# A change to a kernel

A Trainium2 kernel in raw Bass for eight cores. Each change is traced through the code before it is run; then its result is given, and at the end why.

## The inputs

The reference program's inputs, by name, type and shape, before any split over the cores:

~~~text
L0_attn_x: float32 [4, 1024, 128]
L0_attn_ln_w: float32 [128]
L0_attn_ln_b: float32 [128]
L0_attn_W_in: float32 [128, 512]
L0_attn_conv_w: float32 [256, 1, 4]
L0_attn_conv_b: float32 [256]
L0_attn_W_xproj: float32 [256, 136]
L0_attn_W_dt: float32 [8, 256]
L0_attn_b_dt: float32 [256]
L0_attn_A_log: float32 [256, 64]
L0_attn_D: float32 [256]
L0_attn_W_out: float32 [256, 128]
L0_ffn_wqkv: float32 [2, 128, 1536]
L0_ffn_q_scale: float32 [2, 64]
L0_ffn_k_scale: float32 [2, 64]
L0_ffn_wo: float32 [2, 512, 128]
L0_ffn_ln_g: float32 [2, 128]
L0_ffn_ln_b: float32 [2, 128]
L0_ffn_w1: float32 [2, 128, 682]
L0_ffn_b1: float32 [2, 682]
L0_ffn_w2: float32 [2, 341, 128]
L0_ffn_b2: float32 [2, 128]
L0_c: float32 [4, 128]
L0_wmod: float32 [128, 768]
~~~

## The kernel

This version passes the check below. Parts that the changes do not touch are left out, as marked.

~~~python
from contextlib import ExitStack
import numpy as np
import concourse.bass as bass
from concourse import mybir
F32 = mybir.dt.float32
BF16 = mybir.dt.bfloat16
ALU = mybir.AluOpType
ACT = mybir.ActivationFunctionType
AX = mybir.AxisListType.X
P = 128
BATCHES = 4
CORES = 8
PARTS = CORES // BATCHES
L = 1024
BANK = 512
NC2 = L // BANK
D = 128
HALVES = 2
DI = HALVES * P
NS = 64
TAPS = 4
RANK = D // 16
GRP = 32
NG = 2 * NS // GRP
LAYERS = 2
HEADS = 8
DH = 64
WIN = 64
# ... lines 29 to 32 left out
FROWS = [min(P, HID - P * f) for f in range(FB)]
OWN = 9 * WIN
REACH = LAYERS * (WIN + 2)
HALO = 4
LIVE = OWN + HALO
WARM = L - LIVE
OFF = L - OWN
LW = LIVE // NC2
KEPT = L - OWN
assert OWN - REACH + HALO >= KEPT and LIVE % NC2 == 0
AW = OWN + WIN
CW = AW // NC2
A0 = L - AW
# ... lines 46 to 51 left out
CCOLS = [(WIN - HALO, CW), (CW, AW)]
FCOLS = [(WIN, CW), (CW, AW)]
TILES = BANK // P
T_BLOCKS = 4
T_PAIRS = T_BLOCKS // 2
TURNED = T_BLOCKS * P
UPRIGHT = LIVE - TURNED
# ... lines 59 to 71 left out
SILU = "silu_and_others"
# ... lines 73 to 76 left out
class Steps:
    def __init__(self, eng, sem):
        self.eng, self.sem, self.k = eng, sem, 0
    def done(self, inst):
        inst.then_inc(self.sem, 1)
        self.k += 1
        return self.k
    def wait(self, k=None):
        self.eng.wait_ge(self.sem, self.k if k is None else k)
# ... lines 86 to 97 left out
WO_BANKS = (5, 4)
W2_BANKS = (3, 5)
# ... lines 100 to 103 left out
def adaln_block(nc, x, vecs, W_in, conv_w, W_xproj, W_dt, A_log, W_out, wqkv, wo, w1, w2, wmod,
# ... lines 105 to 107 left out
    with ExitStack() as ctx:
        def sb(name, shape, dt=F32):
            return ctx.enter_context(nc.sbuf_tensor(name, shape, dt))
        def sem(name):
            return ctx.enter_context(nc.semaphore(name))
        ps = ctx.enter_context(nc.psum_tensor("ps", [P, 8, BANK], F32))
        def banks(first, n=NC2, rows=slice(0, P)):
            return ps[rows, first:first + n, :].rearrange("p a b -> p (a b)")
        ident = sb("ident", [P, P])
        ident16 = sb("ident16", [P, P], BF16)
        centre = sb("centre", [P, P])
        mean_col = sb("mean_col", [P, 1])
        ln_var = sb("ln_var", [P, NC2, CWIN])
        rstd = sb("rstd", [P, NC2, CWIN])
        minus_half = sb("minus_half", [P, 1])
        xT = sb("xT", [P, L])
        hres = sb("hres", [P, L])
        hf = sb("hf", [P, AW])
        lnA = sb("lnA", [P, L])
# ... lines 127 to 132 stand in the diff
        vec_s = sb("vec_s", [P, sum(VECS.values())])
        at, col = {}, 0
        for name, width in VECS.items():
            at[name], col = vec_s[:, col:col + width], col + width
        qv = at["qk"].rearrange("p (l a) -> p l a", a=4)
        b1s = at["b1"].rearrange("p (l a f) -> p l a f", a=2, f=FB)
        epsv = sb("epsv", [P, 5])
        heads = sb("heads", [P, 2, GRP])
        unhead = sb("unhead", [P, P])
        mask = sb("mask", [P, 2, BANK], BF16)
        ARENA = 35700
        arena = sb("arena", [P, ARENA])
# ... lines 145 to 152 left out
        zs = carve3(HALVES, LIVE)
        zt = carve3(T_BLOCKS, DI)
        gated_t = carve3(T_BLOCKS, DI)
# ... lines 156 to 209 left out
        hs = carve(AW)
        fs = carve(AW)
        gbuf = carve3(FB, CW)
        abuf = carve3(FB, CW)
        qbd = carve(PAIRS * (NWIN + 1) * P).rearrange("p (a w n) -> p a w n", a=PAIRS, w=NWIN + 1)
        kT = carve3(PAIRS, AW)
        vtok = carve3(NWIN, INNER)
        oT = carve3(PAIRS, OWN)
        qcos = carve3(2, CW)
        qsin = carve3(2, CW)
        qsq = carve3(SQUARES, CW)
        ex, pT, pr = (carve3(2, BANK) for _ in range(3))
        nlog = carve(CW)
        ninv = carve(CW)
        nrest = carve(CW)
        nmax = carve3(2, PAIRS)
        qinv = carve3(NWIN + 1, PAIRS)
        ssum = carve3(2, PAIRS)
# ... lines 228 to 241 stand in the diff
        b_in = [sem(f"b_in{k}") for k in range(ROWS_B)]
        mod_loads = [(wmod_s, wmod), (ident[:], k_ident)]
        x_in = [s["x0_in"], s["x1_in"]]
        mamba_loads = [(w_in, W_in),
                       (convw, conv_w[0:P].rearrange("d o k -> o (d k)").broadcast_to([P, P * TAPS])),
                       (conv_cols, conv_w[P:DI].rearrange("d o k -> d (o k)")),
                       (A, A_log.rearrange("(m p) n -> p m n", p=P)),
# ... lines 249 to 261 left out
        def table(act, name):
            act.sem_inc(s["marks"], 1)
            act.preload_act_table_set(name)
        block = ctx.enter_context(nc.Block())
        @block.sync
        def _(sp):
            for ch in range(NC2):
                sp.dma_start(xT[:, ch * BANK:(ch + 1) * BANK], x[:, ch * BANK:(ch + 1) * BANK]).then_inc(x_in[ch], 16)
            for dst, src in mod_loads:
                sp.dma_start(dst, src).then_inc(s["mod_in"], 16)
            for dst, src in mamba_loads:
                sp.dma_start(dst, src).then_inc(s["mamba_in"], 16)
            for dst, src in layer_loads(0):
                sp.dma_start(dst, src).then_inc(weights_in[0], 16)
            sp.dma_start(heads[:], k_heads).then_inc(s["consts_in"], 16)
            def b_load(G):
                sp.dma_start(B_row[G % ROWS_B], b_rows[G:G + 1].broadcast_to([P, L])).then_inc(b_in[G % ROWS_B], 16)
            sp.wait_ge(s["bc_ok"], NC2)
            sp.dma_start(b_rows, bc[0:NS]).then_inc(s["b_out"], 16)
            sp.dma_start(c_rows, bc[NS:2 * NS, WARM:T0]).then_inc(s["c_out"], 16)
# ... lines 282 to 285 left out
            sp.dma_start(C_up, c_rows.unsqueeze(0).broadcast_to([P, NS, UPRIGHT])).then_inc(s["c_in"], 16)
            for G in range(2, ROWS_B):
                b_load(G)
            for G in range(ROWS_B, NS):
                sp.wait_ge(s["dbu_ok"], G - ROWS_B + 1)
                sp.wait_ge(s["dbp_ok"], HALVES * (G - ROWS_B + 1))
                b_load(G)
            sp.wait_ge(s["batch_ok"], NC2)
            for dst, src in layer_loads(1):
                sp.dma_start(dst, src).then_inc(weights_in[1], 16)
            for l in range(LAYERS):
                sp.wait_ge(s["v_ok"], ATILES * (l + 1) + 2)
                sp.dma_start(vtok[0:WIN, 1:NWIN:2, :], vtok[WIN:P, 0:NWIN - 1:2, :]).then_inc(s["v_moved"], 16)
                sp.dma_start(vtok[WIN:P, 1:NWIN:2, :], vtok[0:WIN, 2:NWIN:2, :]).then_inc(s["v_moved"], 16)
            for ch, (c0, c1) in enumerate(FCOLS):
                sp.wait_ge(s["end_ok"], ch + 1)
                sp.dma_start(out[:, c0 - WIN:c1 - WIN], xT[:, A0 + c0:A0 + c1]).then_inc(s["stored"], 16)
            sp.wait_ge(s["stored"], 16 * NC2)
        @block.tensor
        def _(pe):
# ... lines 306 to 315 left out
            def deviations(src, waits):
                for ch in range(NC2):
                    pe.wait_ge(*waits[ch])
                    x_ch = src(ch)
                    pe.matmul(ps[:, 4 + ch, 0:x_ch.shape[1]], centre[:], x_ch, start=True, stop=True)\
                        .then_inc(s["ln_dev"], 1)
            def ln_variances(q):
                for ch in range(NC2):
                    pe.wait_ge(s["ln_sq"], NC2 * q + ch + 1)
                    variances(6 + ch, lnB, ch * BANK, LN_WIDTHS[q]).then_inc(s["ln_var_ps"], 1)
            def ln_roots(q):
                for ch in range(NC2):
                    pe.wait_ge(s["ln_rstd"], NC2 * q + ch + 1)
                    on_all_rows(6 + ch, ch, LN_WIDTHS[q]).then_inc(s["ln_bc"], 1)
            def chunk(ap, ch, width=BANK, first=0):
                return ap[:, first + ch * width:first + (ch + 1) * width]
# ... lines 332 to 359 left out
            for ch in range(NC2):
                pe.wait_ge(s["xn_ok"], ch + 1)
                pe.matmul(ps[:, 2 + ch, :], w_in[:, P:DI], chunk(xn, ch, first=TAPS - 1), start=True, stop=True)\
                    .then_inc(s["xi_ps"], 1)
# ... lines 364 to 366 left out
            for ch in range(NC2):
# ... lines 368 to 370 left out
                mm.then_inc(s["xc_ps"], 1)
            pe.wait_ge(s["conv_ok"], 1)
            for m in range(HALVES):
                for k in (1, 0):
                    pe.wait_ge(s["u_ok"], HALVES - k)
# ... lines 376 to 384 left out
            pe.wait_ge(s["ln_kept"], NC2 * 2)
            for ch in range(NC2):
                bc_rows(ch)
            pe.wait_ge(s["ln_bc"], NC2 * 2)
            pe.wait_ge(s["xn_ok"], NC2)
# ... lines 390 to 393 left out
            mm.then_inc(s["z_ps"], 1)
# ... lines 395 to 398 left out
            mm.then_inc(s["z_ps"], 1)
# ... lines 400 to 404 left out
            mm.then_inc(s["ct_ps"], 1)
# ... lines 406 to 416 left out
            mm.then_inc(s["y_acc"], 1)
            def turn_pair(G, k):
                bank = ps[:, HT_BANK if G < NS - 1 or k == 0 else 6, :]
                pe.wait_ge(s["h_ok"], HALVES * (G + 1))
                if G or k:
                    if G < NS - 1 or k == 0:
                        pe.wait_ge(s["ht_ok"], T_PAIRS * G + k)
                for b in range(2):
                    for m in range(HALVES):
                        tokens = slice(UPRIGHT + (2 * k + b) * P, UPRIGHT + (2 * k + b + 1) * P)
                        mm = pe.transpose(bank[:, b * DI + m * P:b * DI + (m + 1) * P], hst[G % STATES][:, m, tokens],
                                          ident[:])
                mm.then_inc(s["ht_ps"], 1)
            def sum_pair(G, k):
                pe.wait_ge(s["ht_ok"], T_PAIRS * G + k + 1)
                pe.matmul(ps[:, k, :], ident[:], turned_C[(T_PAIRS * G + k) % TURNS], start=False, stop=False,
                          skip_group_check=True).then_inc(s["yt_acc"], 1)
            def sum_upright(G):
                pe.wait_ge(s["hc_ok"], G + 1)
                pe.wait_ge(s["dbu_ok"], min(G + 5, NS))
                pe.matmul(ps[:, UP_BANK, 0:HALVES * UPRIGHT], ident[:], up_C[G % 2].rearrange("p a n -> p (a n)"),
                          start=False, stop=False, skip_group_check=True).then_inc(s["y_up"], 1)
            for G in range(NS):
                turn_pair(G, 0)
                if G:
                    sum_pair(G - 1, 1)
                    sum_upright(G - 1)
                turn_pair(G, 1)
# ... lines 445 to 452 stand in the diff
                    for m in range(HALVES):
                        mm = pe.transpose(ps[:, 7 - 4 * k, m * DI + b * P:m * DI + (b + 1) * P],
                                          gated_t[:, 2 * k + b, m * P:(m + 1) * P], ident[:])
                mm.then_inc(s["back_ps"], 1)
            for ch in range(NC2):
                pe.wait_ge(s["gated"], ch + 1)
                if ch == 0:
# ... lines 460 to 466 stand in the diff
            ln_roots(2)
            def project(l, st):
                ch, j = st // BLOCKS, st % BLOCKS
                c0, c1 = CCOLS[ch]
                col = (j // PAIRS) * INNER + (j % PAIRS) * P
                if j == 0:
                    pe.wait_ge(s["hs_ok"], NC2 * l + ch + 1)
                pe.wait_ge(s["halves_ok"], STEPS * l + st + 1)
                pe.matmul(ps[:, st % 2, 0:c1 - c0], w_qkv[l][:, col:col + P], hs[:, c0:c1], start=True, stop=True)
                pe.matmul(ps[:, 2 + st % 2, 0:c1 - c0], w_rot[l][:, col:col + P], hs[:, c0:c1],
                          start=True, stop=True).then_inc(s["qk_ps"], 1)
            def values(l, t):
                n = ATILES * l + t
                pe.wait_ge(s["v_ok"], n + 1)
                pe.matmul(ps[:, 6 + n % 2, :], hs[:, t * P:(t + 1) * P], w_qkv[l][:, 2 * INNER:],
                          start=True, stop=True).then_inc(s["v_ps"], 1)
            def norms(l, st):
# ... lines 484 to 492 left out
            def query_norms(l, ch):
                pe.wait_ge(s["norm_min"], NC2 * l + ch + 1)
                c0 = CCOLS[ch][0]
                for w in range(max(ch * CWIN, 1), (ch + 1) * CWIN):
                    cols = slice(w * WIN - c0, (w + 1) * WIN - c0)
# ... lines 498 to 502 left out
            def inverse(l, f):
                ch, hp = f // PAIRS, f % PAIRS
                pe.wait_ge(s["norm_min"], NC2 * l + ch + 1)
                rows = slice(hp * GRP, (hp + 1) * GRP)
# ... lines 507 to 533 left out
            def weigh(l, w):
# ... lines 535 to 539 left out
                for hp in range(PAIRS):
                    for h in range(2):
                        head = slice(hp * P + h * DH, hp * P + (h + 1) * DH)
                        mm = pe.matmul(ps[h * DH:(h + 1) * DH, 4, hp * WIN:(hp + 1) * WIN], vtok[:, w, head],
                                       pT[:, n % 2, head], start=True, stop=True, skip_group_check=True)
                mm.then_inc(s["o_ps"], 1)
            def ffn(l, what, ch, f):
                K = NC2 * l + ch
                c0, c1 = FCOLS[ch]
                width = c1 - c0
                if what == "wo":
                    pe.wait_ge(s["o_ok"], NWIN * l + c1 // WIN)
                    if K and ch == 0:
                        pe.wait_ge(s["f_in"], K)
                    for hp in range(PAIRS):
                        mm = pe.matmul(ps[:, WO_BANKS[ch], 0:width], w_o[l][:, hp, :], oT[:, hp, c0 - WIN:c1 - WIN],
                                       start=(hp == 0), stop=(hp == PAIRS - 1))
                    mm.then_inc(s["wo_ps"], 1)
                if what == "dev":
                    pe.wait_ge(s["fs_ok"], K + 1)
                    if ch:
                        pe.wait_ge(s["f_in"], K)
                    pe.matmul(ps[:, 5, 0:width], centre[:], fs[:, c0:c1], start=True, stop=True).then_inc(s["f_dev"], 1)
                if what == "var":
                    pe.wait_ge(s["f_sq"], K + 1)
                    pe.wait_ge(s["f_kept"], K + 1)
                    variances(5, fsq, 0, width).then_inc(s["f_var"], 1)
                if what == "norm":
                    pe.wait_ge(s["f_rstd"], K + 1)
                    on_all_rows(5, ch, width).then_inc(s["f_bc"], 1)
                if what == "ag":
                    rows, o = FROWS[f], f * P
                    a_bank, g_bank = row_banks(ch, f, l == LAYERS - 1)
                    pe.wait_ge(s["f_in"], K + 1)
                    if f == 0 and K:
                        pe.wait_ge(s["f_out"], K + 1)
                    apart = row_banks(ch, 1, l == LAYERS - 1) != row_banks(ch, 0, l == LAYERS - 1)
                    before = f - 1 if apart else f
                    if before > 0:
                        pe.wait_ge(s["ff_ok"], FB * K + before)
                    pe.matmul(ps[0:rows, a_bank, 0:width], w_1[l][:, o:o + rows], fin[:, c0:c1], start=True, stop=True)
                    pe.matmul(ps[0:rows, g_bank, 0:width], w_1[l][:, HID + o:HID + o + rows], fin[:, c0:c1],
                              start=True, stop=True).then_inc(s["ag_ps"], 1)
                if what == "w2":
                    for k, rows in enumerate(FROWS):
                        pe.wait_ge(s["ff_ok"], FB * K + k + 1)
                        mm = pe.matmul(ps[:, W2_BANKS[ch], 0:width], w_2[l][0:rows, k, :], abuf[0:rows, k, 0:width],
                                       start=(k == 0), stop=(k == FB - 1))
                    mm.then_inc(s["w2_ps"], 1)
# ... lines 589 to 591 left out
            for l in range(LAYERS):
# ... lines 593 to 628 left out
        def _(act):
            own = Steps(act, s["act_step"])
            def ln_squares(q):
                width = LN_WIDTHS[q]
                for ch in range(NC2):
                    act.wait_ge(s["ln_dev"], NC2 * q + ch + 1)
                    act.activation(lnB[:, ch * BANK:ch * BANK + width], ps[:, 4 + ch, 0:width],
                                   ACT.Square).then_inc(s["ln_sq"], 1)
            def ln_eps(q):
                tiles = len(blocks_of(LN_WIDTHS[q]))
                for ch in range(NC2):
                    act.wait_ge(s["ln_var_ps"], NC2 * q + ch + 1)
                    act.activation(ln_var[:, ch, 0:tiles], ps[:, 6 + ch, 0:tiles], ACT.Identity, bias=epsv[:, 0:1]).then_inc(s["ln_eps"], 1)
# ... lines 642 to 644 left out
            act.activation(silu_c[:], at["c"], ACT.Silu).then_inc(s["silu_c"], 1)
# ... lines 646 to 650 left out
            act.copy(w_xT, ps[0:RANK, 0, 0:DI]).then_inc(s["wxt_ok"], 1)
            act.wait_ge(s["wstep_ps"], 1)
            act.copy(w_step.rearrange("p a n -> p (a n)"), ps[:, 1, 0:HALVES * DI]).then_inc(s["wstep_ok"], 1)
            for m, src, ready in ((1, u[:, 1, :], (s["conv_ok"], 1)), (0, banks(0), (s["xc_ps"], NC2))):
                act.wait_ge(*ready)
                act.activation(u[:, m, :], src, ACT.Silu, bias=at["conv_b"][:, m:m + 1]).then_inc(s["u_ok"], 1)
            act.wait_ge(s["mamba_in"], 16 * len(mamba_loads))
            table(act, EXP)
            own.done(act.activation(A, A, ACT.Exp))
            own.wait()
            act.mul(A, A, -1.0).then_inc(s["a_ok"], 1)
            for m in range(HALVES):
                act.wait_ge(s["dt_ps"], m + 1)
                act.activation(spY[:, m, :], banks(2 - 2 * m), ACT.Abs, bias=at["b_dt"][:, m:m + 1])\
                    .then_inc(s["sp_abs"], 1)
                act.wait_ge(s["sp_abs"], m + 1)
                act.activation(spY[:, m, :], spY[:, m, :], ACT.Exp, scale=-1.0).then_inc(s["sp_y"], 1)
                act.wait_ge(s["sp_y"], m + 1)
                act.activation(spT[:, m, :], spY[:, m, :], ACT.Identity, scale=-0.25, bias=epsv[:, 4:5])\
                    .then_inc(s["sp_t"], 1)
                act.activation(banks(2 - 2 * m), banks(2 - 2 * m), ACT.Relu, bias=at["b_dt"][:, m:m + 1])\
                    .then_inc(s["sp_relu"], 1)
            act.wait_ge(s["sp_y"], HALVES)
# ... lines 674 to 684 stand in the diff
                if G:
                    act.wait_ge(s["h_ok"], HALVES * (G - 1) + m + 1)
                act.activation(decay(m), steps[:, m, :], ACT.Exp, scale=A[:, m, G:G + 1]).then_inc(s["da_ok"], 1)
            def turned_outputs(G, k):
                n = T_PAIRS * G + k
                bank = ps[:, HT_BANK if G < NS - 1 or k == 0 else 6, :]
                act.wait_ge(s["ht_ps"], n + 1)
                if n >= TURNS:
                    act.wait_ge(s["yt_acc"], n - TURNS + 1)
# ... lines 694 to 696 left out
                o.then_inc(s["ht_ok"], 1)
            act.wait_ge(s["sp_ok"], HALVES)
            act.wait_ge(s["zs_ok"], 2)
            act.wait_ge(s["ct_ok"], 1)
            table(act, EXP)
            act.wait_ge(s["a_ok"], 1)
            for m in range(HALVES):
                act.wait_ge(s["tail_ok"], m + 1)
                decays(0, m)
            decays(1, 0)
            for G in range(1, NS):
                decays(G, 1)
                turned_outputs(G - 1, 0)
# ... lines 710 to 719 stand in the diff
            act.copy(zs[:, :, UPRIGHT:UPRIGHT + 2 * P], ps[:, 7, :].rearrange("p (a n) -> p a n", a=HALVES))\
                .then_inc(s["gated"], 1)
            ln_squares(2)
            ln_eps(2)
            def squares(l, st):
                n = STEPS * l + st
                act.wait_ge(s["qk_ps"], n + 1)
# ... lines 727 to 730 left out
            def value_copy(l, t):
                n = ATILES * l + t
                act.wait_ge(s["v_ps"], n + 1)
                act.copy(vtok[:, 2 * t, :], ps[:, 6 + n % 2, :]).then_inc(s["v_ok"], 1)
# ... lines 735 to 746 left out
            def exps(l, w):
# ... lines 748 to 750 left out
                for hp in range(PAIRS):
                    cols = slice(hp * P, (hp + 1) * P)
# ... lines 753 to 755 left out
            def turned(l, w):
# ... lines 757 to 759 left out
                act.copy(pT[:, n % 2, :], ps[:, 2 + n % 2, :]).then_inc(s["pt_ok"], 1)
            def ffn(l, what, ch, f):
                K = NC2 * l + ch
                width = FCOLS[ch][1] - FCOLS[ch][0]
                if what == "dev":
                    act.wait_ge(s["f_dev"], K + 1)
                    act.activation(fsq[:, 0:width], ps[:, 5, 0:width], ACT.Square).then_inc(s["f_sq"], 1)
                if what == "var":
                    act.wait_ge(s["f_var"], K + 1)
                    tiles = len(blocks_of(width))
                    act.activation(ln_var[:, ch, 0:tiles], ps[:, 5, 0:tiles], ACT.Identity, bias=epsv[:, 0:1]).then_inc(s["f_eps"], 1)
                if what == "ag":
                    rows = FROWS[f]
                    act.wait_ge(s["ag_ps"], FB * K + f + 1)
                    if f == 0 and K:
                        act.wait_ge(s["ff_ok"], FB * K)
                    act.activation(gbuf[0:rows, f, 0:width], ps[0:rows, row_banks(ch, f, l == LAYERS - 1)[1], 0:width],
                                   ACT.Gelu, bias=b1s[0:rows, l, 1, f:f + 1]).then_inc(s["g_ok"], 1)
# ... lines 778 to 821 left out
        def _(dve):
            own = Steps(dve, s["vec_step"])
            def ln_cols(q, ch):
                return slice(ch * BANK, ch * BANK + LN_WIDTHS[q])
            def ln_keep(q):
                width = LN_WIDTHS[q]
                for ch in range(NC2):
                    dve.wait_ge(s["ln_sq"], NC2 * q + ch + 1)
                    dve.tensor_copy(lnA[:, ln_cols(q, ch)], ps[:, 4 + ch, 0:width]).then_inc(s["ln_kept"], 1)
            def ln_end(q, dst, scale, shift, inc, off=0, chunks=range(NC2)):
                n = LN_WIDTHS[q]
                for ch in chunks:
                    cols = ln_cols(q, ch)
                    dve.wait_ge(s["ln_kept"], NC2 * q + ch + 1)
                    dve.wait_ge(s["ln_bc"], NC2 * q + ch + 1)
                    own.done(dve.tensor_tensor(lnA[:, cols], lnA[:, cols], ps[:, 6 + ch, 0:n], ALU.mult))
                    own.wait()
                    part = dst[:, ch * n:(ch + 1) * n]
                    if ch == 0 and off:
                        own.done(dve.tensor_scalar(part, lnA[:, cols], scale, shift, ALU.mult, ALU.add))
                        own.wait()
                        dve.tensor_scalar(part[:, 0:off], part[:, 0:off], at["flag"], None, ALU.mult).then_inc(s[inc], 1)
                    else:
                        dve.tensor_scalar(part, lnA[:, cols], scale, shift, ALU.mult, ALU.add).then_inc(s[inc], 1)
# ... lines 846 to 851 left out
            dve.memset(epsv[:, 4:5], 1.0 / 3.0)
            dve.memset(xn[:, 0:TAPS - 1], 0.0).then_inc(s["consts_ok"], 1)
            ln_keep(0)
            dve.wait_ge(s["mod_ps"], 1)
            dve.tensor_copy(mod[:], ps[:, 0, 0:6]).then_inc(s["mod_sb"], 1)
            dve.wait_ge(s["mod_sb"], 1)
            for j in range(2):
# ... lines 859 to 864 stand in the diff
                own.done(dve.tensor_scalar(gtmp[:, j, 0:1], g, -1.0, None, ALU.mult))
                own.wait()
                own.done(dve.tensor_tensor(gtmp[:, j, 0:1], gtmp[:, j, 0:1], g, ALU.max))
                own.done(dve.tensor_scalar(gtmp[:, j, 1:2], g, 0.0, 2.0, ALU.is_ge, ALU.mult))
# ... lines 869 to 877 stand in the diff
                dve.tensor_tensor(w_taps[:, k, :], w_in[:, 0:P], cw[:, k, :], ALU.mult)
            for m in range(HALVES):
                own.done(dve.tensor_scalar(diagD[:, m, :], ident[:], at["D"][:, m:m + 1], None, ALU.mult))
            own.wait()
            dve.sem_inc(s["prep_ok"], 1)
            dve.tensor_copy(ident16[:], ident[:]).then_inc(s["ident16_ok"], 1)
            ln_keep(1)
            ln_end(1, xn[:, TAPS - 1:], at["ln_w"], at["ln_b"], "xn_ok", off=OFF)
            conv, xi = u[:, 1, :], banks(2)
            dve.wait_ge(s["xi_ps"], NC2)
            own.done(dve.tensor_scalar(conv, xi, conv_cols[:, TAPS - 1:TAPS], None, ALU.mult))
            for k in range(1, TAPS):
                own.wait()
                last = dve.scalar_tensor_tensor(conv[:, k:], xi[:, 0:L - k], conv_cols[:, TAPS - 1 - k:TAPS - k],
                                                conv[:, k:], ALU.mult, ALU.add)
                if k < TAPS - 1:
                    own.done(last)
                else:
                    last.then_inc(s["conv_ok"], 1)
            def series(m):
# ... lines 898 to 900 left out
                own.wait()
                own.done(dve.scalar_tensor_tensor(t, t, -0.5, y, ALU.add, ALU.mult))
                own.wait()
                own.done(dve.scalar_tensor_tensor(t, t, 1.0, y, ALU.add, ALU.mult))
            def step_sizes(m):
# ... lines 906 to 908 left out
                own.wait()
# ... lines 910 to 913 left out
                own.wait()
                dve.sem_inc(s["up_free"], 1)
            def tails(m):
                last = WARM - 1
                dve.memset(steps[:, m, last:WARM], 0.0)
                dve.tensor_tensor_scan(steps[:, m, last - 1::-1], epsv[:, 1:2].broadcast_to([P, last]),
                                       delta_w[:, m, last:0:-1], 0.0, ALU.mult, ALU.add).then_inc(s["tail_ok"], 1)
            def step_inputs(m):
                for d, first, last in ((delta_w[:, m, :], 0, WARM), (steps[:, m, WARM:OFF], WARM, OFF)):
                    dve.scalar_tensor_tensor(du[:, m, first:last], d, at["flag"], u[:, m, first:last], ALU.mult, ALU.mult)
                dve.tensor_tensor(du[:, m, OFF:], steps[:, m, OFF:], u[:, m, OFF:], ALU.mult).then_inc(s["du_ok"], 1)
            series(0)
            for ch in range(NC2):
                dve.wait_ge(s["bc_ps"], ch + 1)
                dve.tensor_copy(bc[:, ch * BANK:(ch + 1) * BANK], ps[:, 4 + ch, :]).then_inc(s["bc_ok"], 1)
# ... lines 929 to 936 left out
            own.wait()
            def early(G):
                dve.wait_ge(b_in[G % ROWS_B], 16 * (G // ROWS_B + 1))
                if G == 2:
                    dve.wait_ge(s["y_acc"], 1)
                if G > 4:
                    dve.wait_ge(s["y_up"], G - 4)
                row = B_row[G % ROWS_B][:, 0:EARLY].unsqueeze(1).broadcast_to([P, HALVES, EARLY])
                dve.tensor_tensor(dBu[G % 3][:, :, 0:EARLY], du_ps, row, ALU.mult).then_inc(s["dbu_ok"], 1)
            def reduce(G, m):
                dve.wait_ge(s["dbu_ok"], G + 1)
                dve.wait_ge(s["dbp_ok"], HALVES * G + m + 1)
                dve.wait_ge(s["da_ok"], HALVES * G + m + 1)
                warm = dBu[G % 3][:, m, 0:WARM]
                return own.done(dve.scalar_tensor_tensor(warm, decay(m)[:, 0:WARM], 1.0, warm, ALU.mult, ALU.mult,
                                                         accum_out=start[:, G % 2, m:m + 1]))
            def scan(G, m, summed):
                own.wait(summed)
                if G >= STATES:
                    dve.wait_ge(s["ht_ps"], T_PAIRS * (G - STATES + 1))
                    dve.wait_ge(s["hc_ok"], G - STATES + 1)
                dve.tensor_tensor_scan(hst[G % STATES][:, m, :], decay(m)[:, WARM:], dBu[G % 3][:, m, WARM:],
                                       start[:, G % 2, m:m + 1], ALU.mult, ALU.add).then_inc(s["h_ok"], 1)
            for G in range(2):
                early(G)
            for G in range(NS):
                summed = reduce(G, 0)
                if G + 2 < NS:
                    early(G + 2)
                scan(G, 0, summed)
# ... lines 967 to 977 stand in the diff
            dve.wait_ge(s["back_ps"], 2)
            dve.wait_ge(s["gated"], 1)
            dve.tensor_copy(zs[:, :, UPRIGHT + 2 * P:], ps[:, 3, :].rearrange("p (a n) -> p a n", a=HALVES))\
                .then_inc(s["gated"], 1)
# ... lines 982 to 987 stand in the diff
            dve.sem_inc(s["halves_ok"], 2)
# ... lines 989 to 999 stand in the diff
                ch, j = st // BLOCKS, st % BLOCKS
                n = STEPS * l + st
                t = 2 * (j // PAIRS)
                c0, c1 = CCOLS[ch]
                if st == 0:
                    dve.wait_ge(weights_ok[l], N_SCALED)
# ... lines 1006 to 1009 left out
                dve.tensor_tensor(qcos[:, st % 2, 0:c1 - c0], ps[:, st % 2, 0:c1 - c0], tables[l][:, t, c0:c1], ALU.mult)
                dve.tensor_tensor(qsin[:, st % 2, 0:c1 - c0], ps[:, 2 + st % 2, 0:c1 - c0], tables[l][:, t + 1, c0:c1],
                                  ALU.mult).then_inc(s["halves_ok"], 1)
            def norm_piece(l, ch, k):
# ... lines 1014 to 1018 left out
                if k == 1:
                    own.wait()
                    own.done(dve.tensor_tensor(t, t, y, ALU.mult))
                if k == 2:
                    own.wait()
                    own.done(dve.scalar_tensor_tensor(y, t, -3.0, y, ALU.add, ALU.mult))
                if k == 3:
                    own.wait()
                    dve.tensor_scalar(y, y, -0.5, 1e12, ALU.mult, ALU.min).then_inc(s["norm_min"], 1)
            def second_head(l, st):
                ch, j = st // BLOCKS, st % BLOCKS
                q0, (c0, c1) = FCOLS[ch][0], CCOLS[ch]
                rows, win = slice(DH, P), "p (w i) -> p w i"
                dve.wait_ge(s["qbd_ok"], 1)
                dve.wait_ge(s["halves_ok"], STEPS * l + st + 3)
                dve.tensor_tensor(qbd[rows, j, q0 // WIN:c1 // WIN, WIN:],
                                  qcos[rows, st % 2, q0 - c0:c1 - c0].rearrange(win, i=WIN),
                                  qsin[rows, st % 2, q0 - c0:c1 - c0].rearrange(win, i=WIN), ALU.add).then_inc(s["q_ok"], 1)
# ... lines 1037 to 1041 left out
            def scaled(l, f):
                ch, hp = f // PAIRS, f % PAIRS
                c0, c1 = CCOLS[ch]
# ... lines 1045 to 1047 left out
                dve.tensor_tensor(kk, kk, ps[:, 6 + f % 2, 0:c1 - c0], ALU.mult).then_inc(s["k_ok"], 1)
            def row_max(l, w):
# ... lines 1050 to 1054 left out
                own.wait()
                dve.tensor_tensor(m, m, qinv[:, w + 1, :], ALU.mult).then_inc(s["max_ok"], 1)
            def row_sum(l, w):
                n = NWIN * l + w
                dve.wait_ge(s["exp_ok"], n + 3)
                dve.tensor_reduce(ssum[:, n % 2, :], ex[:, n % 2, :].rearrange("p (a j) -> p a j", j=P),
                                  AX, ALU.add).then_inc(s["sum_ok"], 1)
# ... lines 1062 to 1066 left out
            def head_out(l, w):
                dve.wait_ge(s["o_ps"], NWIN * l + w + 3)
                dve.tensor_copy(oT[:, :, w * WIN:(w + 1) * WIN],
                                ps[:, 4, 0:PAIRS * WIN].rearrange("p (a i) -> p a i", i=WIN)).then_inc(s["o_ok"], 1)
            def ffn(l, what, ch, f):
                K = NC2 * l + ch
                c0, c1 = FCOLS[ch]
# ... lines 1074 to 1084 stand in the diff
                if what == "norm":
                    dve.wait_ge(s["f_kept"], K + 1)
# ... lines 1087 to 1095 stand in the diff
                    dve.wait_ge(s["g_ok"], FB * K + f + 1)
                    if f == 0 and K:
                        dve.wait_ge(s["w2_ps"], K)
                    dve.scalar_tensor_tensor(abuf[0:rows, f, 0:width],
                                             ps[0:rows, row_banks(ch, f, l == LAYERS - 1)[0], 0:width],
                                             b1s[0:rows, l, 0, f:f + 1], gbuf[0:rows, f, 0:width], ALU.add, ALU.mult)\
# ... lines 1102 to 1119 stand in the diff
                        scaled(l, f)
                    if st < STEPS:
                        halves(l, st)
                    if 0 < (st - 1) % BLOCKS + 1 <= PAIRS and st:
                        second_head(l, st - 1)
                    for k in DVE_NORM_AT.get(st, ()):
                        norm_piece(l, 0, k)
# ... lines 1127 to 1156 left out
        def _(pool):
            def layer_norm(q):
                tiles = len(blocks_of(LN_WIDTHS[q]))
                for ch in range(NC2):
                    pool.wait_ge(s["ln_eps"], NC2 * q + ch + 1)
                    pool.tensor_tensor(rstd[:, ch, 0:tiles], ln_var[:, ch, 0:tiles],
                                       minus_half[:, 0:1].broadcast_to([P, tiles]), ALU.pow)\
                        .then_inc(s["ln_rstd"], 1)
            pool.memset(minus_half[:], -0.5).then_inc(s["pool_step"], 1)
            pool.wait_ge(s["pool_step"], 1)
# ... lines 1167 to 1170 left out
                layer_norm(q)
            pool.wait_ge(weights_in[0], 16 * N_LOADS)
            pool.wait_ge(s["xn_ok"], NC2)
            for a in range(2):
                pool.tensor_copy(head_halves(w_rot[0])[:, :, a, :], head_halves(w_qkv[0])[:, :, 1 - a, :])\
                    .then_inc(weights_ok[0], 1)
            for t in range(4):
# ... lines 1178 to 1183 stand in the diff
                    if G >= 3:
                        pool.wait_ge(s["h_ok"], HALVES * (G - 3) + m + 1)
                    pool.tensor_tensor(dBu[G % 3][:, m, EARLY:], du[:, m, EARLY:], B_row[G % ROWS_B][:, EARLY:], ALU.mult)\
                        .then_inc(s["dbp_ok"], 1)
            def upright_outputs(G):
                pool.wait_ge(s["h_ok"], HALVES * (G + 1))
                if G >= 2:
                    pool.wait_ge(s["y_up"], G - 1)
                row = C_up[:, G, :].unsqueeze(1).broadcast_to([P, HALVES, UPRIGHT])
                pool.tensor_tensor(up_C[G % 2], hst[G % STATES][:, :, 0:UPRIGHT], row, ALU.mult).then_inc(s["hc_ok"], 1)
# ... lines 1194 to 1196 left out
            pool.wait_ge(s["y_acc"], 1)
# ... lines 1198 to 1203 left out
            pool.wait_ge(s["hc_ok"], NS)
# ... lines 1205 to 1209 left out
            def raw(l, st):
                ch, j = st // BLOCKS, st % BLOCKS
                hp, n = j % PAIRS, STEPS * l + st
                c0, c1 = CCOLS[ch]
# ... lines 1214 to 1217 left out
                else:
                    q0, rows, win = FCOLS[ch][0], slice(0, DH), "p (w i) -> p w i"
# ... lines 1220 to 1224 left out
            def probs(l, w):
# ... lines 1226 to 1228 left out
                pool.tensor_tensor(pr[:, n % 2, :].rearrange("p (a j) -> p a j", j=P),
                                   ex[:, n % 2, :].rearrange("p (a j) -> p a j", j=P),
                                   srec[:, n % 2, :].unsqueeze(2).broadcast_to([P, PAIRS, P]),
                                   ALU.mult).then_inc(s["prob_ok"], 1)
            def ffn(l, what, ch, f):
                K = NC2 * l + ch
                width = FCOLS[ch][1] - FCOLS[ch][0]
                if what == "var":
                    tiles = len(blocks_of(width))
                    pool.wait_ge(s["f_eps"], K + 1)
                    pool.tensor_tensor(rstd[:, ch, 0:tiles], ln_var[:, ch, 0:tiles],
                                       minus_half[:, 0:1].broadcast_to([P, tiles]), ALU.pow)\
                        .then_inc(s["f_rstd"], 1)
# ... lines 1242 to 1269 left out
        for f, rows in enumerate(FROWS):
# ... lines 1271 to 1276 left out
def constants(part):
    ident = np.eye(P, dtype=np.float32)
# ... lines 1279 to 1287 left out
    own = np.where(j <= i, np.float32(0), no)
# ... lines 1289 to 1315 left out
    for core in range(CORES):
# ... lines 1317 to 1330 left out
    for core in range(CORES):
# ... lines 1332 to 1338 left out
~~~

## The check

Each version is built for the chip and then run in the instruction-level simulator with its race detector on. The run must end, and the outputs must be finite and agree with the reference within bounds. A version can fail by a data race, a semaphore race, a deadlock, NaN or inf, wrong values, a read of memory that it has not written, or a refusal by the build. The simulator fills memory that was never written with NaN and refuses most reads of bytes that still belong to an earlier tile.

## Change 1, to the kernel above

~~~diff
--- before.py
+++ after.py
@@ -127,6 +127,7 @@
         lnB = sb("lnB", [P, L])
         fin = sb("fin", [P, AW])
         mod = sb("mod", [P, 6])
+        early_mod = sb("early_mod", [P, 2])
         gate = sb("gate", [P, 2])
         gtmp = sb("gtmp", [P, 2, 2])
         silu_c = sb("silu_c", [P, 1])
@@ -228,14 +229,14 @@
         srec = carve3(2, PAIRS)
         fdev, fsq = lnB[:, 0:CW], lnB[:, BANK:BANK + CW]
         names = """consts_in centre_in x0_in x1_in vecs_in warm_up mod_in mamba_in attn_in silu_c mod_ps mod_sb consts_ok prep_ok a_ok
-            ln_dev ln_sq ln_var_ps ln_eps ln_rstd ln_bc ln_kept hres_ok xn_ok xi_ps conv_ok xc_ps z_ps u_ok zs_ok
+            ln_dev ln_sq ln_var_ps ln_eps ln_rstd ln_bc ln_kept hres_ok gate_ok xn_ok xi_ps conv_ok xc_ps z_ps u_ok zs_ok
             wxt_ps wxt_ok wstep_ps wstep_ok bc_ps bc_ok b_out c_out c_in dt_ps sp_abs sp_y sp_t sp_relu sp_ok du_ok up_free up_acc
-            ct_ps ct_ok dbu_ok dbp_ok tail_ok da_ok h_ok hc_ok y_acc ht_ps ht_ok yt_acc y_up silu_z gated gated_t back_ps gated_up
+            ct_ps ct_ok dbu_ok dbp_ok tail_ok da_ok h_ok hc_ok y_acc ht_ps ht_ok yt_acc y_up gated gated_t back_ps gated_up
             mix_ps x1_ok batch_ok
             ident16_ok qbd_ok w0_in w1_in w0_ok w1_ok hs_ok v_ps v_ok v_moved qk_ps sq_ok ss_ps halves_ok raw_ok
             norm_log norm_exp norm_min inv_ps qcol_ps q_ok k_ok
             sim_ps max_ok exp_ok sum_ok rsum_ok prob_ok pt_ps pt_ok o_ps o_ok wo_ps attn_ok fs_ok
-            f_dev f_sq f_kept f_var f_eps f_rstd f_bc f_norm f_in ag_ps g_ok ff_ok w2_ps f_out
+            f_dev f_sq f_kept f_var f_eps f_rstd f_bc f_norm f_in rest_sum rest_ok ag_ps g_ok ff_ok w2_ps f_out
             end_ok stored
             vec_step act_step pool_step marks""".split()
         s = {n: sem(n) for n in names}
@@ -445,8 +446,7 @@
                 sum_pair(G, 0)
             sum_pair(NS - 1, 1)
             sum_upright(NS - 1)
-            for ch in range(NC2):
-                pe.matmul(ps[:, 4 + ch, 0:LW], ident[:], chunk(hres, ch, LW, WARM), start=True, stop=False)
+            pe.wait_ge(s["h_ok"], HALVES * NS)
             for k in range(T_PAIRS):
                 pe.wait_ge(s["gated_t"], k + 1)
                 for b in range(2):
@@ -460,7 +460,7 @@
                     pe.wait_ge(s["gated_up"], 1)
                 for m in range(HALVES):
                     mm = pe.matmul(ps[:, 4 + ch, 0:LW], w_out[:, m, :], chunk(zs[:, m, :], ch, LW),
-                                   start=False, stop=(m == HALVES - 1))
+                                   start=(m == 0), stop=(m == HALVES - 1))
                 mm.then_inc(s["mix_ps"], 1)
             deviations(lambda ch: chunk(xT, ch, CW, A0), [(s["x1_ok"], ch + 1) for ch in range(NC2)])
             ln_variances(2)
@@ -674,11 +674,12 @@
             table(act, LOG)
             for m in range(HALVES):
                 act.activation(spL[:, m, :], spY[:, m, :], ACT.Ln, bias=epsv[:, 1:2]).then_inc(s["sp_ok"], 1)
+            table(act, SILU)
             act.wait_ge(s["z_ps"], 1)
-            act.copy(zt.rearrange("p a n -> p (a n)"), banks(6)).then_inc(s["zs_ok"], 1)
+            act.activation(zt.rearrange("p a n -> p (a n)"), banks(6), ACT.Silu).then_inc(s["zs_ok"], 1)
             act.wait_ge(s["z_ps"], 2)
-            act.copy(zs[:, :, 0:UPRIGHT], ps[:, 4, 0:HALVES * UPRIGHT].rearrange("p (a n) -> p a n", a=HALVES))\
-                .then_inc(s["zs_ok"], 1)
+            act.activation(zs[:, :, 0:UPRIGHT], ps[:, 4, 0:HALVES * UPRIGHT].rearrange("p (a n) -> p a n", a=HALVES),
+                           ACT.Silu).then_inc(s["zs_ok"], 1)
             act.wait_ge(s["ct_ps"], 1)
             act.copy(C_cols.rearrange("p a n -> p (a n)"), ps[:, 5, 0:T_BLOCKS * NS]).then_inc(s["ct_ok"], 1)
             def decays(G, m):
@@ -710,10 +711,6 @@
                 if G + 1 < NS:
                     decays(G + 1, 0)
                 turned_outputs(G - 1, 1)
-            table(act, SILU)
-            act.activation(zt.rearrange("p a n -> p (a n)"), zt.rearrange("p a n -> p (a n)"), ACT.Silu)\
-                .then_inc(s["silu_z"], 1)
-            act.activation(zs[:, :, 0:UPRIGHT], zs[:, :, 0:UPRIGHT], ACT.Silu).then_inc(s["silu_z"], 1)
             for k in range(T_PAIRS):
                 turned_outputs(NS - 1, k)
             act.wait_ge(s["back_ps"], 1)
@@ -859,6 +856,8 @@
                 one = mod[:, 1 + 3 * j:2 + 3 * j]
                 own.done(dve.tensor_scalar(one, one, 1.0, None, ALU.add))
             own.wait()
+            for j in range(2):
+                dve.tensor_scalar(early_mod[:, j:j + 1], mod[:, 3 + j:4 + j], at["flag"], None, ALU.mult)
             ln_end(0, hres, mod[:, 1:2], mod[:, 0:1], "hres_ok")
             for j in range(2):
                 g = mod[:, 2 + 3 * j:3 + 3 * j]
@@ -869,9 +868,9 @@
                 own.wait()
                 own.done(dve.tensor_scalar(gtmp[:, j, 0:1], gtmp[:, j, 0:1], 0.25, None, ALU.max))
                 own.wait()
-                own.done(dve.scalar_tensor_tensor(gate[:, j:j + 1], gtmp[:, j, 1:2], -1.0, gtmp[:, j, 0:1],
-                                                  ALU.add, ALU.mult))
-            own.wait()
+                dve.scalar_tensor_tensor(gate[:, j:j + 1], gtmp[:, j, 1:2], -1.0, gtmp[:, j, 0:1],
+                                         ALU.add, ALU.mult).then_inc(s["gate_ok"], 1)
+            dve.wait_ge(s["gate_ok"], 2)
             dve.wait_ge(s["mamba_in"], 16 * len(mamba_loads))
             cw = convw.rearrange("p (d k) -> p k d", k=TAPS)
             for k in range(TAPS):
@@ -967,11 +966,11 @@
                 summed = reduce(G, 1)
                 scan(G, 1, summed)
             for k in range(T_PAIRS):
-                dve.wait_ge(s["silu_z"], 1)
+                dve.wait_ge(s["zs_ok"], 1)
                 dve.wait_ge(s["yt_acc"], T_PAIRS * (NS - 1) + k + 1)
                 dve.tensor_tensor(gated_t[:, pair_of(k), :].rearrange("p a n -> p (a n)"), ps[:, k, :],
                                   zt[:, pair_of(k), :].rearrange("p a n -> p (a n)"), ALU.mult).then_inc(s["gated_t"], 1)
-            dve.wait_ge(s["silu_z"], 2)
+            dve.wait_ge(s["zs_ok"], 2)
             dve.wait_ge(s["y_up"], NS)
             dve.tensor_tensor(zs[:, :, 0:UPRIGHT], ps[:, UP_BANK, 0:HALVES * UPRIGHT].rearrange("p (a n) -> p a n", a=HALVES),
                               zs[:, :, 0:UPRIGHT], ALU.mult).then_inc(s["gated_up"], 1)
@@ -982,6 +981,7 @@
             for ch in range(NC2):
                 cols = slice(WARM + ch * LW, WARM + (ch + 1) * LW)
                 dve.wait_ge(s["mix_ps"], ch + 1)
+                dve.wait_ge(s["pool_step"], 3)
                 dve.scalar_tensor_tensor(xT[:, cols], ps[:, 4 + ch, 0:LW], gate[:, 0:1], xT[:, cols],
                                          ALU.mult, ALU.add).then_inc(s["x1_ok"], 1)
             ln_keep(2)
@@ -989,11 +989,28 @@
             for name in ("k_ok", "f_out", "o_ok"):
                 dve.sem_inc(s[name], 1)
             dve.memset(hs[DH:P, 0:1], 0.0)
-            def shift(ch):
-                c0, c1 = ch * CW, (ch + 1) * CW
-                dve.tensor_copy(hs[0:DH, c0:c1], hf[0:DH, c0:c1])
-                c0 = max(c0, 1)
-                dve.tensor_copy(hs[DH:P, c0:c1], hf[DH:P, c0 - 1:c1 - 1]).then_inc(s["hs_ok"], 1)
+            dve.memset(fs[DH:P, 0:WIN + 1], 0.0)
+            def shifted(ch, make, dst, inc):
+                c0, c1 = ch
+                make(dst[0:DH, c0:c1], slice(0, DH), c0, c1)
+                last = min(c1, AW - 1)
+                make(dst[DH:P, c0 + 1:last + 1], slice(DH, P), c0, last).then_inc(s[inc], 1)
+            def block_norm(ch):
+                n, cols = CW, ln_cols(2, ch)
+                dve.wait_ge(s["ln_kept"], NC2 * 2 + ch + 1)
+                dve.wait_ge(s["ln_bc"], NC2 * 2 + ch + 1)
+                own.done(dve.tensor_tensor(lnA[:, cols], lnA[:, cols], ps[:, 6 + ch, 0:n], ALU.mult))
+                own.wait()
+                def scaled_norm(out, rows, a, b):
+                    at0 = ch * BANK - ch * CW
+                    if a < WIN:
+                        dve.tensor_scalar(out[:, 0:WIN - a], lnA[rows, at0 + a:at0 + WIN], early_mod[rows, 1:2],
+                                          early_mod[rows, 0:1], ALU.mult, ALU.add)
+                        out, a = out[:, WIN - a:], WIN
+                    return dve.tensor_scalar(out, lnA[rows, at0 + a:at0 + b], mod[rows, 4:5], mod[rows, 3:4],
+                                             ALU.mult, ALU.add)
+                shifted((ch * CW, (ch + 1) * CW), scaled_norm, hs, "hs_ok")
+                scaled_norm(hf[:, ch * CW:(ch + 1) * CW], slice(0, P), ch * CW, (ch + 1) * CW).then_inc(s["batch_ok"], 1)
             def second_heads(n):
                 return n // BLOCKS * PAIRS + min(n % BLOCKS, PAIRS) if n > 0 else 0
             def halves(l, st):
@@ -1074,11 +1091,10 @@
                 width = c1 - c0
                 if what == "wo":
                     dve.wait_ge(s["wo_ps"], K + 1)
-                    dve.tensor_tensor(hf[:, c0:c1], hf[:, c0:c1], ps[:, WO_BANKS[ch], 0:width], ALU.add).then_inc(s["attn_ok"], 1)
-                    dve.wait_ge(s["attn_ok"], K + 1)
-                    dve.tensor_copy(fs[0:DH, c0:c1], hf[0:DH, c0:c1])
-                    a, b = c0 + (ch > 0), min(c1 + 1, AW)
-                    dve.tensor_copy(fs[DH:P, a:b], hf[DH:P, a - 1:b - 1]).then_inc(s["fs_ok"], 1)
+                    def attended(out, rows, a, b):
+                        return dve.tensor_tensor(out, hf[rows, a:b], ps[rows, WO_BANKS[ch], a - c0:b - c0], ALU.add)
+                    shifted((c0, c1), attended, fs, "fs_ok")
+                    attended(hf[:, c0:c1], slice(0, P), c0, c1).then_inc(s["attn_ok"], 1)
                 if what == "dev":
                     dve.wait_ge(s["f_sq"], K + 1)
                     dve.tensor_copy(fdev[:, 0:width], ps[:, 5, 0:width]).then_inc(s["f_kept"], 1)
@@ -1087,9 +1103,18 @@
                     dve.wait_ge(s["f_bc"], K + 1)
                     dve.tensor_tensor(fdev[:, 0:width], fdev[:, 0:width], ps[:, 5, 0:width], ALU.mult)\
                         .then_inc(s["f_norm"], 1)
+                    if l == LAYERS - 1:
+                        dve.wait_ge(s["attn_ok"], K + 1)
+                        rest = hf[:, c0:c1]
+                        dve.tensor_scalar(rest, rest, at["b2"][:, l:l + 1], gate[:, 1:2], ALU.add, ALU.mult)\
+                            .then_inc(s["rest_sum"], 1)
                     dve.wait_ge(s["f_norm"], K + 1)
                     dve.tensor_scalar(fin[:, c0:c1], fdev[:, 0:width], at["ln_g"][:, l:l + 1],
                                       at["ln_b2"][:, l:l + 1], ALU.mult, ALU.add).then_inc(s["f_in"], 1)
+                    if l == LAYERS - 1:
+                        dve.wait_ge(s["rest_sum"], ch + 1)
+                        own_cols = xT[:, A0 + c0:A0 + c1]
+                        dve.tensor_tensor(own_cols, own_cols, hf[:, c0:c1], ALU.add).then_inc(s["rest_ok"], 1)
                 if what == "ag":
                     rows = FROWS[f]
                     dve.wait_ge(s["ag_ps"], FB * K + f + 1)
@@ -1102,18 +1127,20 @@
                         .then_inc(s["ff_ok"], 1)
                 if what == "w2":
                     dve.wait_ge(s["w2_ps"], K + 1)
-                    dve.scalar_tensor_tensor(hf[:, c0:c1], ps[:, W2_BANKS[ch], 0:width], at["b2"][:, l:l + 1], hf[:, c0:c1],
-                                             ALU.add, ALU.add).then_inc(s["f_out"], 1)
-                    dve.wait_ge(s["f_out"], K + 2)
+                    dve.wait_ge(s["attn_ok"], K + 1)
                     if l < LAYERS - 1:
-                        shift(ch)
+                        def layer_out(out, rows, a, b):
+                            return dve.scalar_tensor_tensor(out, ps[rows, W2_BANKS[ch], a - c0:b - c0],
+                                                            at["b2"][rows, l:l + 1], hf[rows, a:b], ALU.add, ALU.add)
+                        shifted((c0, c1), layer_out, hs, "hs_ok")
+                        layer_out(hf[:, c0:c1], slice(0, P), c0, c1).then_inc(s["f_out"], 1)
                     else:
-                        dve.scalar_tensor_tensor(xT[:, A0 + c0:A0 + c1], hf[:, c0:c1], gate[:, 1:2],
+                        dve.wait_ge(s["rest_ok"], ch + 1)
+                        dve.scalar_tensor_tensor(xT[:, A0 + c0:A0 + c1], ps[:, W2_BANKS[ch], 0:width], gate[:, 1:2],
                                                  xT[:, A0 + c0:A0 + c1], ALU.mult, ALU.add).then_inc(s["end_ok"], 1)
             for ch in range(NC2):
-                ln_end(2, hf, mod[:, 4:5], mod[:, 3:4], "batch_ok", off=WIN, chunks=(ch,))
-                dve.wait_ge(s["batch_ok"], ch + 1)
-                shift(ch)
+                block_norm(ch)
+            dve.wait_ge(s["batch_ok"], NC2)
             for l in range(LAYERS):
                 for st in range(STEPS + 1):
                     for f in SCALED_AT.get(st, ()):
@@ -1178,6 +1205,12 @@
                 pool.tensor_tensor(tables[0][:, t, :], tables[0][:, t, :], qv[:, 0, t:t + 1].broadcast_to([P, AW]),
                                    ALU.mult).then_inc(weights_ok[0], 1)
             pool.wait_ge(weights_ok[0], N_SCALED)
+            pool.wait_ge(s["gate_ok"], 1)
+            pool.wait_ge(s["ln_dev"], NC2 * 2)
+            pool.tensor_tensor(hres[:, WARM:], hres[:, WARM:], gate[:, 0:1].broadcast_to([P, LIVE]), ALU.mult)\
+                .then_inc(s["pool_step"], 1)
+            pool.wait_ge(s["pool_step"], 2)
+            pool.tensor_tensor(xT[:, WARM:], xT[:, WARM:], hres[:, WARM:], ALU.add).then_inc(s["pool_step"], 1)
             def inject(G):
                 pool.wait_ge(b_in[G % ROWS_B], 16 * (G // ROWS_B + 1))
                 for m in range(HALVES):
~~~

### Trace

1. The hunks, in diff order.
 - `early_mod` [P, 2] is added in SBUF, 8 bytes per partition.
 - Semaphores: `gate_ok`, `rest_sum`, `rest_ok` are new; `silu_z` is gone.
 - PE: the two `hres` matmuls into banks 4 and 5 go, a wait on `h_ok` comes, and the `w_out` matmuls start their own group.
 - ACT: `zt` and `zs` are taken from PSUM with Silu, and the late Silu pass goes.
 - DVE: `early_mod` is written; `gate` increments `gate_ok`; waits move from `silu_z` to `zs_ok`; x1 waits for `pool_step` 3.
 - DVE: `shift` becomes `shifted` and `block_norm`, with a memset of `fs`.
 - DVE FFN: "wo", "norm" and "w2" are rewritten.
 - Pool: `hres` is scaled by the gate and added into `xT`.

2. Semaphores. The name list now holds about 126 entries, plus `ROWS_B`. The Trainium skill's overview gives 256 on the core, of which some are reserved, so this likely closes. No printed wait still names `silu_z`.

3. `early_mod`. Columns 0 and 1 are `mod[:, 3]` and `mod[:, 4]` times the flag, written after the `own.wait()` that covers the +1. `mod` depends on `at["c"]` through `silu_c`, and the flag lies in the same `vec_s`. The load lines are left out, but `mod_ps` already follows a read of `vec_s`. The reads come in `block_norm`, after many later `own.wait()`s.

4. Is the `hres` term lost? Before, x1 = xT + gate·(hres + mix). Pool now forms gate·hres and adds it to `xT`, and DVE adds gate·mix, so the algebra holds. Pool waits for `ln_dev` 4: deviations 0 gives 2 and deviations 1 on `hres` gives 4, so PE's reads of both are finished. `gate_ok` 1 means column 0 of the gate. `pool_step` goes 1 (memset), 2, 3, on the printed increments. DVE's `pool_step` 3 wait precedes its `xT` write, and PE reads `xT` after `x1_ok`. Pool had already waited for `xn_ok` 2, which DVE gives after the gates, so no cycle arises here.

5. PE mix group. `start=(m == 0)` clears the bits of bank 4 or 5, and m = 1 accumulates. The added `h_ok` 128 wait is already implied by `hc_ok` 64 in `sum_upright(63)`. This closes.

6. Silu. `zs_ok` counts 1 for `zt` and 2 for `zs`, and DVE waits for 1 and then 2. `table(act, SILU)` precedes both, and `table(act, EXP)` follows before the decays. The values equal those of the later pass.

7. `block_norm` and `shifted`. AW = 640, CW = 320.
 - ch 0 fills `hs[64:, 1:321]` from columns 0..319.
 - ch 1 has last = 639 and fills 321:640 from 320..638.
 - Column 0 is memset, so coverage is complete.
 - `lnA` offset for ch 1: 512 − 320 + 320 = 512, which is right.
 - Partition starts agree between inputs and outputs (0 or 64).
 - `hs_ok` and `batch_ok` get one increment per chunk.

8. Does `fs[64:, 64]` = 0 change values? It formerly held `hf[64:, 63]`. With flag 0 that was zero. With flag 1, column 64 lies inside the first `REACH` columns, which `KEPT` discards: 576 − 132 + 4 = 448. Finite and harmless.

9. "wo". `shifted((c0, c1), attended, fs, "fs_ok")` increments `fs_ok`, and only then does `attended(hf[:, c0:c1], ...)` read the same PSUM bank a third time. For ch 0 that bank is `WO_BANKS[0]` = 5. PE "dev" waits for `fs_ok` K + 1 and, at ch 0, for nothing else, then writes `ps[:, 5, 0:width]`. Inside these two functions nothing orders that write after DVE's last read. The PSUM page calls such an overlap a collision. PE's schedule between "wo" and "dev" (lines 593 to 628) is left out. Chunk 0's "wo" needs only `o_ok` 5, so other window work with its own waits on DVE may sit between the two. This race is therefore possible, not certain. For ch 1 the bank is 4 and "dev" writes 5, so no conflict arises.

10. "norm" in the last layer. `rest_sum` counts 1 and 2 by ch, and so does `rest_ok`. `hf` becomes (hf + b2)·gate and is added to `xT`; w2 then adds gate·ps. The algebra matches. The `attn_ok` waits use K + 1, and `attn_ok` counts once per K.

11. "w2" and `f_out`. The old code incremented `f_out` for every K. The new code does so only under `if l < LAYERS - 1:`, by `layer_out(hf[:, c0:c1], ...).then_inc(s["f_out"], 1)`. The else branch ends in `.then_inc(s["end_ok"], 1)`. What still waits on `f_out`? PE "ag", untouched: `if f == 0 and K: pe.wait_ge(s["f_out"], K + 1)`. The counts, with LAYERS = 2 and NC2 = 2:
 - Initial `dve.sem_inc` over `k_ok`, `f_out`, `o_ok`: `f_out` = 1.
 - K = 0: no wait; its w2 makes 2.
 - K = 1: waits for 2, met; its w2 makes 3.
 - K = 2 (l = 1, ch 0): waits for 3, met; its w2 increments only `end_ok`.
 - K = 3 (l = 1, ch 1): waits for 4, and the value stays at 3.

12. Could another increment supply the fourth? The old DVE wait `f_out` ≥ K + 2 at K = 3 asked for 5, which is the preset plus four w2 increments, so the passing code accounts for all of them with the printed lines. No added line increments `f_out` in the last layer. PE stops before the first "ag" matmul of K = 3; `ag_ps` never reaches that block, so ACT's Gelu, DVE's "ag" and the last "w2" never run. `end_ok` stays at 1, and SP waits for `end_ok` 2 for ever.

13. Does any earlier fault come for certain? In w2 of layer 0, `hs_ok` also precedes the last read of bank 3 or 5. PE's layer-1 `project` at st = 1 writes bank 3, but what is queued before it stands in lines left out; possible only. `hf` read by layer 1's `attended` follows many DVE waits on later own work.

14. Weighing. The missing `f_out` increment stops PE at K = 3 on every schedule. The bank 5 overlap of step 9 would come earlier, at K = 0, but rests on unseen schedule lines. The forecast is a hang in the last layer's second chunk, with a data race on bank 5 as the main alternative.

Verdict before the run: it deadlocks (chance of passing: 3 in 100).

### Result

The version failed with a data race.

~~~text
RaceCondition: Single-core race (core 0)
WRITE(hf) without proper synchronization with prior op READ(hf) which is DVE instruction #508, but this WRITE is only synchronized with DVE instructions through #506.
Prior Instruction I-5274 : DVE TensorTensor wait:S[wo_ps]>=1 out=[dt.float32@arena_set+7402:[[35700, 64], [1, 256]]] in=[dt.float32@hf_set+64:[[640, 64], [1, 256]], dt.float32@ps_set+2560:[[4096, 64], [1, 256]]] op=AluOpType.add 
Current Instruction I-5276 : DVE TensorTensor out=[dt.float32@hf_set+64:[[640, 128], [1, 256]]] in=[dt.float32@hf_set+64:[[640, 128], [1, 256]], dt.float32@ps_set+2560:[[4096, 128], [1, 256]]] op=AluOpType.add  update:S[attn_ok]++1
~~~

## Trying a fix

I-5276, the in-place `attended(hf[:, c0:c1], ...)` of "wo", writes all 128 partitions of `hf` from column 64. I-5274, DVE instruction #508, is the lower-half read made by `shifted` in the same columns. I-5276 is synchronized only through #506, because the change issues it without a wait. `ps_set+2560` is bank 5, hence ch 0. The repair must wait for `fs_ok` K + 1, whose increment follows both reads. `layer_out` has the same slip: `hs_ok` must reach K + 3. Both pieces also announce before the third PSUM read, so PE "dev" needs `attn_ok`, and layer 1's `project` needs `f_out`. Step 11's missing `f_out` in the last layer needs an increment after `end_ok`. Waits keep the fused reads and early announcements.

~~~diff
--- before.py
+++ after.py
@@ -472,4 +472,6 @@
                 if j == 0:
                     pe.wait_ge(s["hs_ok"], NC2 * l + ch + 1)
+                    if l:
+                        pe.wait_ge(s["f_out"], NC2 * l + ch)
                 pe.wait_ge(s["halves_ok"], STEPS * l + st + 1)
                 pe.matmul(ps[:, st % 2, 0:c1 - c0], w_qkv[l][:, col:col + P], hs[:, c0:c1], start=True, stop=True)
@@ -558,4 +560,5 @@
                 if what == "dev":
                     pe.wait_ge(s["fs_ok"], K + 1)
+                    pe.wait_ge(s["attn_ok"], K + 1)
                     if ch:
                         pe.wait_ge(s["f_in"], K)
@@ -1095,4 +1098,5 @@
                         return dve.tensor_tensor(out, hf[rows, a:b], ps[rows, WO_BANKS[ch], a - c0:b - c0], ALU.add)
                     shifted((c0, c1), attended, fs, "fs_ok")
+                    dve.wait_ge(s["fs_ok"], K + 1)
                     attended(hf[:, c0:c1], slice(0, P), c0, c1).then_inc(s["attn_ok"], 1)
                 if what == "dev":
@@ -1134,4 +1138,5 @@
                                                             at["b2"][rows, l:l + 1], hf[rows, a:b], ALU.add, ALU.add)
                         shifted((c0, c1), layer_out, hs, "hs_ok")
+                        dve.wait_ge(s["hs_ok"], NC2 * (l + 1) + ch + 1)
                         layer_out(hf[:, c0:c1], slice(0, P), c0, c1).then_inc(s["f_out"], 1)
                     else:
@@ -1139,4 +1144,6 @@
                         dve.scalar_tensor_tensor(xT[:, A0 + c0:A0 + c1], ps[:, W2_BANKS[ch], 0:width], gate[:, 1:2],
                                                  xT[:, A0 + c0:A0 + c1], ALU.mult, ALU.add).then_inc(s["end_ok"], 1)
+                        dve.wait_ge(s["end_ok"], ch + 1)
+                        dve.sem_inc(s["f_out"], 1)
             for ch in range(NC2):
                 block_norm(ch)
~~~

Each in-place `hf` write now follows its two readers, and PE follows the third PSUM read. The counts fit: `hs_ok` reaches 3 and 4 in layer 0's w2, and `f_out` runs 1, 2, 3, 4, 5, so K = 3 meets its wait for 4. Every new wait is on an increment queued just before it or on one whose PE matmuls stand earlier in PE's queue. The remaining risk is a further race or wrong values in the last layer, which the first run never reached. Chance of passing: 82 in 100.

The patched version passed the check.

The pass fits the `fs_ok` wait as a cure; the patched version was not run on a chip. No run tested a hunk alone. The tries' "keep the fused reads and early announcements" is half false: PE "dev" and layer 1's `project` now also wait for the last update. That overlap is given up, and further than the banks ask: at ch 1 "dev" writes bank 5 while the last update reads bank 4, and `project` waits at j = 0, although it first writes bank 3 at j = 1. That `project` "needs" `f_out` guesses at left-out lines 593 to 628.

## Why change 1 failed

The deciding rule is the checker's: an earlier DVE read must be ordered before a DVE overwrite by a wait or an explicit drain. Queue order is not accepted, and an increment between the two is not enough while DVE does not wait for it. Before the change no such order was needed inside "wo": it wrote `hf` first, waited for `attn_ok` K + 1, and only then copied from it.

On a chip this pair is likely harmless: the Trainium skill's Vector page models an instruction as held until all earlier ones finish when its start quadrant changes, as happens here between partitions 0, 64 and 0. That is a model, not run.

The trace in hindsight. Step 9 quoted exactly the guilty pair, but examined only PSUM bank 5. It never asked what orders the in-place `hf` write after the two `hf` reads. Step 13 considered `hf` only as layer 1's `attended` reads it and, for w2, again looked only at banks, although `layer_out` has the same read-then-overwrite form.

Step 14 ranked the hang first, yet this race lies at K = 0, long before K = 3. The `f_out` count of step 11 holds when recounted (value 3, wait for 4), but the run stopped before it. The patched version has neither that hang nor the open order on bank 5 from step 9.

To carry over. When a change moves an in-place update after same-engine reads of the buffer it overwrites, check that the engine, before the update, waits for a count that is reached only after the last such read, or drains explicitly. The count may come from that read, from a later compute instruction of the same engine, or from another engine that has itself waited for the read. An increment from which no wait leads back to the writing engine does not satisfy this race detector.
